# A change to a kernel

A Trainium2 kernel in raw Bass. Each change is traced through the code before it is run; then its result is given, and at the end why.

## The inputs

From the reference program:

~~~python
kernel_name = 'mk_gnn_ffn_d1_gnn_r32_d356f4'
~~~

The reference program's inputs, by name, type and shape:

~~~text
x: float32 [10000, 512]
src: int32 [10000]
dst: int32 [10000]
L0_gnn_W_self: float32 [3, 512, 512]
L0_gnn_W_neigh: float32 [3, 512, 512]
L0_gnn_b: float32 [3, 512]
L0_ffn_Wg: float32 [512, 8]
L0_ffn_W1: float32 [8, 512, 64]
L0_ffn_b1: float32 [8, 64]
L0_ffn_W2: float32 [8, 64, 512]
L0_ffn_b2: float32 [8, 512]
L0_ffn_ln_g: float32 [512]
L0_ffn_ln_b: float32 [512]
L0_ffn_out_g: float32 [512]
L0_ffn_out_b: float32 [512]
~~~

## The kernel

This version passes the check below. Parts that the changes do not touch are left out, as marked.

~~~python
from contextlib import ExitStack
import concourse.bass as bass
from concourse import mybir
ALU = mybir.AluOpType
ACT = mybir.ActivationFunctionType
AX = mybir.AxisListType
F32 = mybir.dt.float32
F16 = mybir.dt.float16
I32 = mybir.dt.int32
U32 = mybir.dt.uint32
P = 128
N = 10000
E = 10000
D = 512
KC = D // P
LAYERS = 3
EXPERTS = 8
HIDDEN = 64
EPT = P - 1
T = -(-E // EPT)
TN = -(-N // P)
NLAST = N - (TN - 1) * P
NP_, NF = 80, N // 80
# ... lines 24 to 33 stand in the diff
BIG = float(1 << 20)
LN_EPS = 1e-5
CARRY = 2.0 ** 14
WUP = 2.0 ** 12
LN_UP = 2.0 ** 10
H_UP = 2.0 ** 14
FF_UP = 2.0 ** 13
Y_LN, Y_H = 2.0 ** 8, 2.0 ** 13
ROOT_D = 22.63
class Tile:
    def __init__(self, U, j, k, run=0):
        self.U, self.j, self.k, self.run = U, j, k, run
    def __add__(self, n):
        return Tile(self.U, self.j, self.k + n, self.run)
    @property
    def t(self):
        return self.j * self.U + self.k
    @property
    def n(self):
        return self.t + self.run * T
    def slot(self, ring):
        return self.k % ring
    def landed(self, ring):
        before = self.run * ((T + ring - 1 - self.k % ring) // ring)
        return 16 * (self.j * (self.U // ring) + self.k // ring + 1 + before)
def run_steps(eng, U, tiles, stages, begin, end, run=0):
    offs = [o for o, _ in stages]
    first = U if min(offs) >= 0 else U * (-(-(2 - min(offs)) // U))
    last = first + (tiles - 1 - max(max(offs), 0) - first) // U * U
# ... lines 63 to 97 left out
    for sem, n in waits:
# ... lines 99 to 197 left out
def build(nc, x, src, dst, W_self, W_neigh, b, Wg, W1, b1, W2, b2, ln_g, ln_b, out_g, out_b, out):
    with ExitStack() as ctx:
        def sb(name, shape, dt=F32):
            return ctx.enter_context(nc.sbuf_tensor(name, shape, dt))
        def ps(name, shape, dt=F32):
            return ctx.enter_context(nc.psum_tensor(name, shape, dt))
        def sem(name):
            return ctx.enter_context(nc.semaphore(name))
        def dram(name, shape, dt):
            return nc.dram_tensor(name, shape, dt)
        Yd = [dram(f"y_rows{l}", [N, 2 * D], F16) for l in range(LAYERS)]
        Sd0 = dram("self_rows0", [N, D], F32)
        Sd = [None] + [dram(f"self_rows{l}", [SLOTS, D], F32) for l in (1, 2)]
        info = dram("node_info", [N, 2], F32)
        table = dram("slot_table", [SLOTS, 2], F32)
        NAMES = ["n0", "s0", "n1", "s1", "n2", "s2", "w1", "w2"]
        WT = {n: sb(f"w_{n}", [P, 2, KC, D], F16) for n in NAMES}
        wg16 = sb("wg16", [P, KC, 2 * EXPERTS], F16)
        b2s = sb("b2s", [3 * EXPERTS, D], F16)
        raw = sb("raw", [P, 2, KC, D])
        sq = sb("sq", [P, KC, D])
        ups = sb("ups", [P, 16])
        downs = sb("downs", [P, 16])
        nrm = sb("nrm", [P, 16])
        cmax = sb("cmax", [P, 16])
        bias = sb("bias", [P, LAYERS, D])
        b1b = sb("b1b", [P, D])
        ogb = sb("ogb", [P, D])
        obb = sb("obb", [P, D])
        wgr = sb("wgr", [P, KC, EXPERTS])
        wgs = sb("wgs", [P, KC, EXPERTS])
        bgb = sb("bgb", [P, EXPERTS])
        b2r = sb("b2r", [3 * EXPERTS, D])
        b2h = sq[0:3 * EXPERTS, 3, 0:D // 2].bitcast(F16)
        sqb2 = sb("sqb2", [EXPERTS, D])
        rowmask = sb("rowmask", [3 * EXPERTS, 1])
        gcol = sb("gcol", [P, KC])
        bcol = sb("bcol", [P, KC])
        bmat = sb("bmat", [P, KC, P])
        small = sb("small", [P, 16])
        ones = sb("ones", [P, P])
        iden = sb("iden", [P, P])
        iden16 = sb("iden16", [P, P], F16)
# ... lines 241 to 246 stand in the diff
        node_no = sb("node_no", [NP_, NF])
        tile128 = sb("tile128", [P, 1])
        rowval = sb("rowval", [P, 1])
        halfpow = sb("halfpow", [P, 2])
        mhalf2 = sb("mhalf2", [P, 2])
        expo = sb("expo", [P, 1], U32)
        colT = sb("colT", [P, T])
        srcT = sb("srcT", [P, T], U32)
        pinT = sb("pinT", [P, T], U32)
        poutT = sb("poutT", [P, T], U32)
        invdeg = sb("invdeg", [P, T])
        invs = sb("invs", [P, LAYERS, T])
        area = sb("area", [P, 12288])
        G = [sb(f"G{i}", [P, 2 * D], F16) for i in range(2)]
        G += [area[:, 22 * D + D * i:23 * D + D * i].bitcast(F16) for i in range(GRING - 2)]
        Sm = [sb(f"Sm{i}", [P, P], F16) for i in range(GRING)]
        Sl = [sb(f"Sl{i}", [P, D]) for i in range(2)]
        X = [sb(f"X{i}", [P, D]) for i in range(2)]
        R = [sb(f"R{i}", [P, D]) for i in range(2)]
        RR = [sb(f"RR{i}", [P, D]) for i in range(2)]
        junk = sb("junk", [P, D])
        HH = [sb(f"HH{i}", [P, 2, D], F16) for i in range(2)]
        HT = [sb(f"HT{i}", [P, 2, KC, P], F16) for i in range(2)]
        YB = [sb(f"YB{i}", [P, 2 * D], F16) for i in range(2)]
        SB = [sb(f"SB{i}", [P, D]) for i in range(2)]
        idx = [[sb(f"idx{a}{i}", [P, 1], U32) for i in range(GRING if a == 0 else 2)] for a in range(3)]
        ss = sb("ss", [P, 2])
        ssm = sb("ssm", [P, 2])
        scl = sb("scl", [P, 2])
        st6 = sb("st6", [P, 6])
        mv = sb("mv", [P, 2, 2])
        gi = sb("gi", [P, 2, 8], U32)
        gv = sb("gv", [P, 2, 40])
        wv = sb("wv", [P, 2, EXPERTS])
        nmr = sb("nmr", [P, 2])
        vinv = sb("vinv", [P, 2])
        c2row = sb("c2row", [2, P], F16)
        b1s = sb("b1s", [2, D], F16)
        b1h = sq[0:2, 3, 0:D // 2].bitcast(F16)
        psA = [ps(f"psA{i}", [P, D]) for i in range(2)]
        psT = [ps(f"psT{i}", [P, 2, KC, P], F16) for i in range(2)]
        psY = [ps(f"psY{i}", [P, D]) for i in range(2)]
        psS = [ps(f"psS{i}", [P, D]) for i in range(2)]
        s_const = sem("s_const")
        s_constv = sem("s_constv")
        s_wload = [sem(f"s_wload{i}") for i in range(2)]
        s_free = sem("s_free")
        s_ranks = sem("s_ranks")
        s_sq = sem("s_sq")
        s_sqb = sem("s_sqb")
        s_cn = sem("s_cn")
        s_cmax = sem("s_cmax")
        s_nrm = sem("s_nrm")
        s_scale = sem("s_scale")
        s_whi = sem("s_whi")
        s_wlo = sem("s_wlo")
        s_bload = sem("s_bload")
        s_dv = sem("s_dv")
        s_pl = sem("s_pl")
        s_bm = sem("s_bm")
        s_ffb = sem("s_ffb")
        s_wgain = sem("s_wgain")
        s_epad = sem("s_epad")
        s_eload = sem("s_eload")
        s_tab = sem("s_tab")
        s_tabp = sem("s_tabp")
        s_infoz = sem("s_infoz")
        s_sc = [sem(f"s_scat{i}") for i in range(2)]
        s_nload = sem("s_nload")
        s_tload = sem("s_tload")
        s_tinit = sem("s_tinit")
        s_scat_in = sem("s_scat_in")
        s_scat_cp = sem("s_scat_cp")
        s_tables = sem("s_tables")
        def view(at, parts, n, dt=F32):
            v = area[0:parts, at:at + n]
            return v if dt is F32 else v.bitcast(dt)
        eDi, eNi, eSi = (view(P * i, T, EPT, I32) for i in range(3))
        eD, eN, eL, eCS, eEX, eM, eT1 = (view(P * (3 + i), T, P) for i in range(7))
        eCOL, eSLOT, eDEG, eDST, eSRC, eSC = (view(P * (10 + i), T, P) for i in range(6))
        pm_row = view(P * 16, 1, P)
        pm_col = view(P * 17, T, 2)
        dstT = view(P * 18, P, 80, U32)
        infoT = view(P * 19, P, 160).rearrange("p (t two) -> p t two", two=2)
        cpI = [view(P * (21 + i), P, 8, U32) for i in range(2)]
        cpV = [view(P * (21 + i) + 16, P, 16).rearrange("p (t two) -> p t two", two=2) for i in range(2)]
        zero = view(P * 23, NP_, 2 * NF)
        tinit = view(P * 25, T, 2 * P).rearrange("p (k two) -> p k two", two=2)
        stot = view(P * 27, T, 1)
        smat = view(P * 28, T, NP_)
        iu = view(P * 29, T, 2 * T)
        NB = 0
        nI = view(NB, NP_, 2 * NF).rearrange("p (k two) -> p k two", two=2)
        nZ, nCZ, nR, nSL, nDG = (view(NB + P * (2 + i), NP_, NF) for i in range(5))
        Fj = view(NB + P * 7, NP_, T)
        S1 = view(NB + P * 8, NP_, T)
        slotT = view(P * 9, P, 80, U32)
        ndT = view(P * 10, P, 160).rearrange("p (t two) -> p t two", two=2)
# ... lines 345 to 355 left out
        ctx.enter_context(nc.allow_non_contiguous_dma(reason="the layernorm's gain and bias, as columns"))
# ... lines 357 to 370 left out
        FH = [rawf[:, D * (2 + i):D * (3 + i)].bitcast(F16).rearrange("p (a n) -> p a n", a=2) for i in range(2)]
        FT = [rawf[:, D * (4 + i):D * (5 + i)].bitcast(F16).rearrange("p (a c n) -> p a c n", a=2, c=KC)
              for i in range(2)]
        W24 = [sb(f"W24_{i}", [P, 3 * EXPERTS], F16) for i in range(2)]
        WTT = [sb(f"WTT{i}", [3 * EXPERTS, P], F16) for i in range(2)]
# ... lines 376 to 388 left out
        psW = psS[1][:, :].bitcast(F16)
# ... lines 390 to 398 left out
        def _(sp):
# ... lines 400 to 406 left out
            sp.dma_start(info.rearrange("(p k) two -> p (k two)", p=NP_), zero).then_inc(s_tinit, 16)
            sp.dma_start(table.rearrange("(p k) two -> p k two", p=T), tinit).then_inc(s_tinit, 16)
# ... lines 409 to 439 left out
            def load_x(t):
                after(sp, s.rr, (t + -1).n)
                rows = P if not (isinstance(t.t, int) and t.t == TN - 1) else NLAST
                sp.dma_start(X[t.slot(2)][0:rows, :], x[bass.ds(t.t * P, rows), :]).then_inc(s.x[t.slot(2)], 16)
            def store(t):
# ... lines 445 to 447 left out
                sp.dma_start(Yd[0][bass.ds(t.t * P, rows), :], YB[t.slot(2)][0:rows, :]).then_inc(s.ys[t.slot(2)], 16)
                sp.wait_ge(s.sev, (t + 1).n)
                sp.dma_start(Sd0[bass.ds(t.t * P, rows), :], SB[t.slot(2)][0:rows, :]).then_inc(s.s2[t.slot(2)], 16)
# ... lines 451 to 453 left out
            for l in (1, 2):
# ... lines 455 to 459 left out
                def load_self(t, s=s, l=l):
                    after(sp, s.r, (t + -1).n)
                    sp.dma_start(Sl[t.slot(2)][:, :], Sd[l - 1][bass.ds(t.t * P, P), :]).then_inc(s.xs[t.slot(2)], 16)
                def store_self(t, s=s, l=l):
                    sp.wait_ge(s.sev, (t + 1).n)
                    sp.dma_start(Sd[l][bass.ds(t.t * P, P), :], SB[t.slot(2)][:, :]).then_inc(s.s2[t.slot(2)], 16)
# ... lines 466 to 472 left out
            def load_self3(t):
                after(sp, s.r, (t + -1).n)
                sp.dma_start(Sl[t.slot(2)][:, :], Sd[2][bass.ds(t.t * P, P), :]).then_inc(s.xs[t.slot(2)], 16)
            run_tiles(sp, 8, T, [(6, load_self3)], 2)
        @block.gpsimd
        def _(pool):
            node_limit = pool.alloc_register("node_limit")
            slot_limit = pool.alloc_register("slot_limit")
            pool.reg_mov(node_limit, N - 1)
            pool.reg_mov(slot_limit, SLOTS - 1)
            n = [0]
            def link(ins):
                n[0] += 1
                ins.then_inc(s_pl, 1)
                pool.wait_ge(s_pl, n[0])
            pool.memset(ones[:, :], 1.0).then_inc(s_const, 1)
            link(pool.memset(iden[:, :], 0.0))
            link(pool.affine_select(out=iden[:, :], in_=iden[:, :], compare_op=ALU.not_equal, fill=1.0, base=0,
                                    pattern=[[-1, P]], channel_multiplier=1))
            link(pool.memset(upper[:, :], 1.0))
            link(pool.affine_select(out=upper[:, :], in_=upper[:, :], compare_op=ALU.is_gt, fill=0.0, base=0,
                                    pattern=[[1, P]], channel_multiplier=-1))
            link(pool.iota(iota_i[:, 0:P], [[1, P]], base=0, channel_multiplier=0))
            link(pool.iota(iota_i[:, P:2 * P], [[EPT, P]], base=0, channel_multiplier=0))
            link(pool.iota(iota_i[:, 2 * P:2 * P + EPT], [[1, EPT]], base=1, channel_multiplier=EPT))
            link(pool.iota(iota_i[:, 3 * P - 1:3 * P], [[1, 1]], base=0, channel_multiplier=P))
            link(pool.iota(node_no_i[:, :], [[1, NF]], base=0, channel_multiplier=NF))
            link(pool.memset(rowval[:, :], 1.0))
            link(pool.memset(rowval[0:1, :], CARRY))
            link(pool.memset(halfpow[:, 0:1], 0.5))
            link(pool.memset(halfpow[:, 1:2], -0.5))
            link(pool.memset(mhalf2[:, :], -0.5))
            link(pool.memset(rowmask[:, :], 1.0))
            pool.memset(rowmask[0:1, :], 1.0).then_inc(s_const, 1)
            def columns(index, value, to, limit, rows, i, at, count, copied):
                pool.tensor_copy(cpI[i][0:rows, 0:count], index[0:rows, bass.ds(at, count)]).then_inc(s_scat_cp, 1)
                pool.tensor_copy(cpV[i][0:rows, 0:count, :], value[0:rows, bass.ds(at, count), :]
                                 ).then_inc(s_scat_cp, 1)
                hold(pool, s_const, (s_scat_cp, copied))
                for k in range(count):
                    pool.indirect_dma_start(
                        to[:, :], bass.IndirectOffsetOnAxis(ap=cpI[i][0:rows, k:k + 1], axis=0),
                        cpV[i][0:rows, k, :], None, bounds_check=limit, oob_is_err=False).then_inc(s_sc[i], 16)
            def largest_norm(m):
                pool.wait_ge(s_cmax, m + 1)
# ... lines 518 to 529 stand in the diff
                after(pool, s.rr, (t + -1).n)
                pool.tensor_tensor(scl[:, t.slot(2):t.slot(2) + 1], ssm[:, t.slot(2):t.slot(2) + 1],
# ... lines 532 to 539 stand in the diff
                pool.dma_start(nI, info.rearrange("(p k) two -> p k two", p=NP_)).then_inc(s_nload, 16)
            def slot_columns(t):
# ... lines 542 to 548 stand in the diff
                for i in range(2):
                    pool.wait_ge(s_sc[i], 1280)
                pool.dma_start(tI, table.rearrange("(p k) two -> p k two", p=T)).then_inc(s_tload, 16)
            run_plan(pool, 2, TN, [(3, dev0)],
                     [(WSTEP(m) + 2, largest_norm, m) for m in range(N_FIRST, len(NAMES))]
                     + [(STEP_GATE + 2, largest_norm, CG), (STEP_INFO, info_done, None),
                        (STEP_SCATTER, slot_columns_in, None), (STEP_SCATTER + 20, slot_columns_done, None)],
                     [(0, STEP_INFO, info_columns), (STEP_SCATTER, STEP_SCATTER + 20, slot_columns)])
            pool.wait_ge(s_tables, 1)
            for l in (1, 2, 3):
                s = ph[l]
                U = 4
                last = ph[l - 1]
                tiles = TN if l == 1 else T
                for i in range(2):
                    pool.wait_ge(last.ys[i], (2 if l == 3 else 1) * 16 * ((tiles + 1 - i) // 2))
                    if l == 1:
                        pool.wait_ge(last.s2[i], 16 * ((tiles + 1 - i) // 2))
                def gather(t, s=s, l=l):
                    i = t.slot(GRING)
                    after(pool, s.agg, (t + (1 - GRING)).n)
                    pool.tensor_copy(idx[0][i][:, :], srcT[:, bass.ds(t.t, 1)]).then_inc(s.idx, 1)
                    hold(pool, s_const, (s.idx, (t + 1).n))
                    pool.indirect_dma_start(G[i][:, :], None, Yd[l - 1][:, :],
                                            bass.IndirectOffsetOnAxis(ap=idx[0][i][:, 0:1], axis=0),
                                            bounds_check=node_limit, oob_is_err=False).then_inc(s.g[i], 16)
                def by_node(t, s=s, l=l):
                    i = t.slot(2)
                    own = Tile(t.U, t.j, t.k)
# ... lines 578 to 582 left out
                    pool.tensor_copy(idx[1][i][:, :], pinT[:, bass.ds(t.t, 1)]).then_inc(done, 1)
                    to, frm = (Sl[i], Sd0) if l == 1 else (X[i], x)
                    hold(pool, s_const, (done, (own + 1).n))
                    pool.indirect_dma_start(to[:, :], None, frm[:, :],
                                            bass.IndirectOffsetOnAxis(ap=idx[1][i][:, 0:1], axis=0),
                                            bounds_check=node_limit, oob_is_err=False
# ... lines 589 to 597 left out
                def put_y(t, s=s, l=l):
                    i = t.slot(2)
                    if not (isinstance(t.t, int) and t.t < 2):
                        pool.wait_ge(s.ys[i], (t + -2).landed(2))
                    pool.tensor_copy(idx[2][i][:, :], poutT[:, bass.ds(t.t, 1)]).then_inc(s.idx_out, 1)
                    hold(pool, s_const, (s.idx_out, (t + 1).n), (s.yhi, (t + 1).n), (s.ylo, (t + 1).n))
                    pool.indirect_dma_start(Yd[l][:, :], bass.IndirectOffsetOnAxis(ap=idx[2][i][:, 0:1], axis=0),
                                            YB[i][:, :], None, bounds_check=node_limit, oob_is_err=False
# ... lines 606 to 621 left out
            def xob(t):
                t = own(t)
                pool.wait_ge(f3.y, (t + 1).n)
                pool.tensor_tensor(X2[t.slot(8)], X2[t.slot(8)], obb[:, :], ALU.add).then_inc(f3.xob, 1)
# ... lines 626 to 641 left out
            def put_out(t):
                t = own(t)
                i = t.slot(2)
                if not (isinstance(t.t, int) and t.t < 2):
                    pool.wait_ge(f3.out[i], (t + -2).landed(2))
                pool.tensor_copy(idx[2][i][:, :], poutT[:, bass.ds(t.t, 1)]).then_inc(f3.idx, 1)
                hold(pool, s_const, (f3.idx, (t + 1).n), (f3.o, (t + 1).n))
                pool.indirect_dma_start(out[:, :], bass.IndirectOffsetOnAxis(ap=idx[2][i][:, 0:1], axis=0),
                                        OUT[i], None, bounds_check=node_limit, oob_is_err=False
# ... lines 651 to 656 left out
        def _(act):
            act.wait_ge(s_bload, 16 * 12)
            def squares(m):
                name = NAMES[m]
                act.wait_ge(s_wload[m % 2], 64 * (m // 2 + 1))
                if name == "w1":
                    act.wait_ge(s_wgain, 1)
# ... lines 664 to 671 left out
            def gate_squares():
                act.wait_ge(s_wgain, 2)
# ... lines 674 to 676 left out
            for m in range(N_FIRST):
# ... lines 678 to 685 left out
            def yhi(t, l):
# ... lines 687 to 689 left out
                if not (isinstance(t.t, int) and t.t < 2):
                    act.wait_ge(s.ys[i], (t + -2).landed(2))
                k = Y_LN / (WUP * LN_UP) if l == 0 else Y_H / (WUP * H_UP)
                act.activation(YB[i][:, 0:D], psY[i][:, :], ACT.Copy, scale=k).then_inc(s.yhi, 1)
            rest = range(N_FIRST, len(NAMES))
# ... lines 695 to 697 left out
            def carry_hi(t, l):
# ... lines 699 to 704 left out
                act.wait_ge(s.g[o], nxt.landed(GRING))
# ... lines 706 to 723 left out
            def first_carry(l):
                act.wait_ge(ph[l].g[0], Tile(GRING, 0, 0, l - 1).landed(GRING))
# ... lines 726 to 763 left out
                act.activation(gv[:, i, 9:10], gv[:, i, 8:9], ACT.Tanh, scale=0.5).then_inc(f3.th, 1)
            def fhi(t):
                t = own(t)
                i = t.slot(2)
                act.wait_ge(f3.hs, (t + 1).n)
                after(act, f3.th2, (t + -1).n)
                act.activation(FH[i][:, 0, :], HS[i], ACT.Copy, scale=ups[:, CB:CB + 1]).then_inc(f3.hhi, 1)
            def thc(t):
                t = own(t)
                i = t.slot(2)
                act.wait_ge(f3.th2, (t + 1).n)
                after(act, f3.cmb, (t + -1).n)
                act.activation(WTT[i][:, :], psW[0:24, 0:P], ACT.Copy).then_inc(f3.wtt, 1)
                act.activation(FT[i], psH[:, :, :, :], ACT.Copy).then_inc(f3.thc, 1)
            run_tiles(act, 8, T, [(0, txc), (4, lambda t: carry_hi(t, 3)), (-1, gelu), (-1, gate),
                                  (4, lambda t: relu(t, 3)), (-2, fhi), (2, yf), (2, xhi), (-3, thc)], 2)
        @block.vector
        def _(dve):
            n = [0]
            def link(ins):
                n[0] += 1
                ins.then_inc(s_dv, 1)
                dve.wait_ge(s_dv, n[0])
            dve.memset(eDi, -1).then_inc(s_epad, 1)
            dve.memset(eNi, -1).then_inc(s_epad, 1)
            dve.memset(eSi, 0).then_inc(s_epad, 1)
            dve.memset(zero, 0.0).then_inc(s_infoz, 1)
            link(dve.memset(tinit[:, :, 0:1], BIG))
            dve.memset(tinit[:, :, 1:2], 1.0).then_inc(s_infoz, 1)
# ... lines 793 to 798 stand in the diff
            link(dve.tensor_copy(node_no[:, :], node_no_i[:, :]))
            link(dve.tensor_reduce(small[0:24, 0:1], iden[0:24, 8:16], AX.X, ALU.add))
            dve.tensor_scalar(rowmask[:, :], small[0:24, 0:1], -1.0, 1.0, ALU.mult, ALU.add).then_inc(s_constv, 1)
            def scales(c, k):
                dve.wait_ge(s_nrm, k)
                if c == C["w1"]:
                    link(dve.tensor_reduce(small[:, 2:3], b1b[:, :], AX.X, ALU.max, apply_absolute_value=True))
                    link(dve.tensor_scalar(nrm[:, c:c + 1], small[:, 2:3], 1.0 / 32, nrm[:, c:c + 1], ALU.mult, ALU.max))
                bits = nrm[:, c:c + 1].bitcast(U32)
                link(dve.tensor_scalar(expo[:, :], bits, 0x7F800000, None, ALU.bitwise_and))
                link(dve.tensor_scalar(downs[:, c:c + 1], expo[:, :].bitcast(F32), 0.5 / WUP, None, ALU.mult))
                link(dve.tensor_scalar(ups[:, c:c + 1].bitcast(U32), expo[:, :], 0x7F800000, None, ALU.bitwise_xor))
                return dve.tensor_scalar(ups[:, c:c + 1], ups[:, c:c + 1], WUP, None, ALU.mult)
            dve.wait_ge(s_eload, 96)
            r1 = slice(0, EPT)
            link(dve.tensor_copy(eD[:, r1], eDi))
            link(dve.tensor_copy(eN[:, r1], eNi))
            link(dve.tensor_copy(eSRC[:, 1:P], eSi))
            link(dve.memset(eSRC[:, 0:1], 0.0))
            link(dve.tensor_tensor(eL[:, r1], eD[:, r1], eN[:, r1], ALU.not_equal))
            link(dve.tensor_tensor_scan(eCS[:, r1], ones[0:T, r1], eL[:, r1], 0.0, ALU.mult, ALU.add))
            link(dve.tensor_copy(stot, eCS[:, EPT - 1:EPT]))
            link(dve.tensor_tensor(eEX[:, r1], eCS[:, r1], eL[:, r1], ALU.subtract))
            link(dve.tensor_scalar(eT1[:, r1], eEX[:, r1], stot, None, ALU.is_lt))
            link(dve.scalar_tensor_tensor(eCOL[:, 1:P], eEX[:, r1], 1.0, eT1[:, r1], ALU.add, ALU.mult))
            link(dve.tensor_copy(eCOL[:, 0:1], eCOL[:, 1:2]))
            link(dve.tensor_tensor(eM[:, r1], eL[:, r1], edge_no[0:T, :], ALU.mult))
            link(dve.memset(eSC[:, 0:1], 0.0))
            link(dve.tensor_tensor_scan(eSC[:, 1:P], eM[:, r1], eM[:, r1], 0.0, ALU.max, ALU.max))
# ... lines 828 to 838 left out
            link(dve.tensor_scalar(eSLOT[:, :], eCOL[:, :], tile128[0:T, 0:1], None, ALU.add))
            link(dve.scalar_tensor_tensor(eDST[:, 1:P], eD[:, r1], -BIG, eL[:, r1], ALU.add, ALU.mult))
            link(dve.memset(eDST[:, 0:1], 0.0))
            dve.tensor_scalar(eDST[:, :], eDST[:, :], BIG, None, ALU.add).then_inc(s_tab, 1)
            dve.wait_ge(s_tabp, 3)
            link(dve.memset(dstT[:, 79:80].bitcast(I32), int(BIG)))
            link(dve.memset(infoT[:, 79:80, :], 0.0))
            link(dve.tensor_copy(colT[:, :], psA[1][:, 0:T]))
            link(dve.tensor_copy(infoT[:, 0:T, 0], psA[1][:, T:2 * T]))
            link(dve.tensor_copy(infoT[:, 0:T, 1], psA[1][:, 2 * T:3 * T]))
            link(dve.tensor_copy(dstT[:, 0:T], psA[1][:, 3 * T:4 * T]))
# ... lines 850 to 853 left out
            dve.tensor_scalar(small[:, 0:1], ones[:, 0:1], 1.0, None, ALU.mult).then_inc(s_bm, 1)
# ... lines 855 to 868 left out
            def gain():
# ... lines 870 to 873 left out
                link(dve.tensor_tensor(b1b[:, :], psA[1][:, :], b1b[:, :], ALU.add))
# ... lines 875 to 877 left out
                dve.tensor_scalar(small[:, 0:1], ones[:, 0:1], 1.0, None, ALU.mult).then_inc(s_wgain, 1)
                for c in range(KC):
                    link(dve.tensor_scalar(wgs[:, c, :], wgr[:, c, :], gcol[:, c:c + 1], None, ALU.mult))
                dve.tensor_scalar(small[:, 0:1], ones[:, 0:1], 1.0, None, ALU.mult).then_inc(s_wgain, 1)
# ... lines 882 to 885 left out
            def gate_parts():
# ... lines 887 to 891 left out
                link(dve.tensor_scalar(small[:, 3:4], nrm[:, c1:c1 + 1], ROOT_D, small[:, 2:3], ALU.mult, ALU.add))
                link(dve.tensor_scalar(small[:, 3:4], small[:, 3:4], 1.0, None, ALU.max))
                link(dve.tensor_scalar(expo[:, :], small[:, 3:4].bitcast(U32), 0x7F800000, None, ALU.bitwise_and))
# ... lines 895 to 902 left out
                link(dve.scalar_tensor_tensor(b1s[:, :], sq[0:2, 1, :], iden[0:2, 1:2], sq[0:2, 2, :], ALU.mult, ALU.add))
# ... lines 904 to 916 left out
                link(dve.tensor_scalar(small[0:24, 4:5], rowmask[:, 0:1], -1.0, 1.0, ALU.mult, ALU.add))
                link(dve.scalar_tensor_tensor(b2s[:, :], lo24, small[0:24, 4:5], hi24, ALU.mult, ALU.add))
            for m in range(N_FIRST):
# ... lines 920 to 925 left out
            def stats0(t):
                i = t.slot(2)
                dve.wait_ge(s.x[i], t.landed(2))
# ... lines 929 to 934 left out
                dve.tensor_scalar(ssm[:, i:i + 1], mv[:, i, 1:2], LN_EPS, None, ALU.add).then_inc(s.ss, 1)
# ... lines 936 to 950 left out
                after(dve, s.sp, (t + -1).n)
                dve.tensor_copy(HT[i][:, :, :, :], psT[i][:, :, :, :]).then_inc(s.ht, 1)
            def ylo(t, l):
                s = ph[l]
                i = t.slot(2)
                dve.wait_ge(s.yhi, (t + 1).n)
                k = Y_LN / (WUP * LN_UP) if l == 0 else Y_H / (WUP * H_UP)
                dve.scalar_tensor_tensor(YB[i][:, D:2 * D], psY[i][:, :], k, YB[i][:, 0:D], ALU.mult, ALU.subtract
                                         ).then_inc(s.ylo, 1)
            def sev(t, l):
                s = ph[l]
                i = t.slot(2)
                dve.wait_ge(s.sp, (t + 1).n)
                if not (isinstance(t.t, int) and t.t < 2):
                    dve.wait_ge(s.s2[i], (t + -2).landed(2))
                c = C[f"s{l}"]
                dve.scalar_tensor_tensor(SB[i][:, :], psS[i][:, :], downs[:, c:c + 1], bias[:, l, :],
                                         ALU.mult, ALU.add).then_inc(s.sev, 1)
            def unplaced_nodes():
                link(dve.tensor_scalar(smat, ones[0:T, 0:NP_], stot, None, ALU.mult))
                link(dve.tensor_copy(iu[:, 0:T], iden[0:T, 0:T]))
                link(dve.tensor_copy(iu[:, T:2 * T], upper[0:T, 0:T]))
                dve.wait_ge(s_nload, 16)
                link(dve.tensor_scalar(nZ, nI[:, :, 0], 0.0, None, ALU.is_equal))
                link(dve.tensor_tensor_scan(nCZ, ones[0:NP_, 0:NF], nZ, 0.0, ALU.mult, ALU.add))
                dve.tensor_copy(small[0:NP_, 5:6], nCZ[:, NF - 1:NF]).then_inc(s_tab, 1)
            def node_ranks():
                dve.wait_ge(s_tabp, 4)
                link(dve.tensor_copy(small[0:NP_, 6:7], psA[1][0:NP_, 0:1]))
                link(dve.tensor_scalar(S1, psA[1][0:NP_, 1:1 + T], 1.0, None, ALU.add))
                link(dve.tensor_tensor(Fj, iota127[0:NP_, 0:T], psA[1][0:NP_, 1 + T:1 + 2 * T], ALU.subtract))
                link(dve.tensor_tensor(nR, nCZ, nZ, ALU.subtract))
                dve.tensor_scalar(nR, nR, small[0:NP_, 6:7], None, ALU.add).then_inc(s_ranks, 1)
                dve.wait_ge(s_ranks, 1)
            def free_slots(t):
                for c in range(5):
                    at = bass.ds((t + -STEP_SLOTS).t * 5 + c, 1)
                    dve.scalar_tensor_tensor(junk[0:NP_, c * T:(c + 1) * T], Fj, nR[:, at], S1, ALU.is_le, ALU.mult,
                                             accum_out=nSL[:, at]).then_inc(s_free, 1)
            def slots_by_node():
                dve.wait_ge(s_free, NF)
                link(dve.tensor_tensor(nSL, nSL, nR, ALU.add))
                link(dve.tensor_tensor(nSL, nSL, nZ, ALU.mult))
                link(dve.tensor_tensor(nSL, nSL, nI[:, :, 0], ALU.add))
                dve.tensor_scalar(nDG, nI[:, :, 1], 1.0, None, ALU.max).then_inc(s_tab, 1)
            def slots_turned():
                dve.wait_ge(s_tabp, 5)
                link(dve.tensor_copy(slotT[0:NF, :], psA[1][0:NF, 0:NP_]))
                link(dve.tensor_copy(ndT[0:NF, :, 0], psA[1][0:NF, NP_:2 * NP_]))
                dve.tensor_copy(ndT[0:NF, :, 1], psA[1][0:NF, 2 * NP_:3 * NP_]).then_inc(s_scat_in, 1)
            def slot_table_loaded():
                dve.wait_ge(s_tload, 16)
                link(dve.tensor_copy(tA, tI[:, :, 0]))
                dve.tensor_copy(tB, tI[:, :, 1]).then_inc(s_tab, 1)
            def tables():
                dve.wait_ge(s_tabp, 6)
                link(dve.tensor_copy(permf, psA[1][:, 0:T]))
                link(dve.tensor_copy(degf, psA[1][:, T:2 * T]))
                link(dve.tensor_copy(poutT[:, :], permf))
                link(dve.scalar_tensor_tensor(pinT[:, :], permf, float(N), permf, ALU.is_lt, ALU.mult))
                link(dve.reciprocal(invdeg[:, :], degf))
                for l in range(LAYERS):
                    c = C[f"n{l}"]
                    link(dve.tensor_scalar(invs[:, l, :], invdeg[:, :], downs[:, c:c + 1],
                                           WUP / (Y_LN if l == 0 else Y_H), ALU.mult, ALU.mult))
                dve.tensor_scalar(small[:, 0:1], ones[:, 0:1], 1.0, None, ALU.mult).then_inc(s_tables, 1)
            rest = range(N_FIRST, len(NAMES))
            run_plan(dve, 2, TN,
                     [(2, norm0), (0, lambda t: ylo(t, 0)), (1, lambda t: turn(t, 0)), (3, stats0),
                      (0, lambda t: sev(t, 0))],
                     [(WSTEP(m) + 2, weight_norm, m) for m in rest] + [(WSTEP(m) + 3, weight_scale, m) for m in rest]
                     + [(WSTEP(m) + 4, weight_lo, m) for m in rest]
                     + [(WSTEP(C["w1"]), gain, None), (STEP_GATE + 2, gate_norm, None),
                        (STEP_GATE + 3, gate_parts, None), (STEP_SLOTS - 2, unplaced_nodes, None),
                        (STEP_SLOTS, node_ranks, None), (STEP_SLOTS + NF // 5, slots_by_node, None),
                        (STEP_SCATTER - 1, slots_turned, None), (STEP_TABLES, slot_table_loaded, None),
                        (STEP_TABLES + 2, tables, None)],
                     [(STEP_SLOTS, STEP_SLOTS + NF // 5, free_slots)])
            def one_hot(t, l):
# ... lines 1030 to 1036 stand in the diff
                i, o = t.slot(2), (t + 1).slot(GRING)
                if isinstance(t.t, int) and t.t == T - 1:
                    return
                dve.wait_ge(s.chi, (t + 1).n - t.run)
                dve.scalar_tensor_tensor(G[o][0:1, D:2 * D], psA[0 if l == 3 else i][0:1, :], 1.0 / CARRY,
                                         G[o][0:1, 0:D], ALU.mult, ALU.subtract).then_inc(s.clo, 1)
            def combine(t, l):
                s = ph[l]
                i = t.slot(2)
                if l == 1:
                    dve.wait_ge(s.x[i], t.landed(2))
                else:
                    dve.wait_ge(s.xs[i], Tile(t.U, t.j, t.k, l - 2).landed(2))
                dve.wait_ge(s.agg, (t + 1).n)
                after(dve, s.rr, (t + -1).n)
                dve.scalar_tensor_tensor(R[i][:, :], psA[0 if l == 3 else i][:, :], invs[:, l - 1, bass.ds(t.t, 1)],
                                         Sl[i][:, :], ALU.mult, ALU.add).then_inc(s.r, 1)
            def sum_squares(t, l):
                s = ph[l]
                i = t.slot(2)
                dve.wait_ge(s.r, (t + 1).n)
                dve.scalar_tensor_tensor(junk[:, :], R[i][:, :], 0.0, R[i][:, :], ALU.max, ALU.mult,
                                         accum_out=ss[:, i:i + 1]).then_inc(s.dv2, 1)
            def sum_floor(t, l):
                s = ph[l]
                i = t.slot(2)
                dve.wait_ge(s.dv2, (t + 1).n)
                after(dve, s.sc, (t + -1).n)
                up = 1.0 if l == 3 else H_UP ** -2
# ... lines 1066 to 1080 left out
            def x2(t):
# ... lines 1082 to 1085 left out
                dve.wait_ge(s.xg[i], t.landed(2))
                after(dve, f3.o, (t + -7).n)
                dve.scalar_tensor_tensor(X2[q], RR[i][:, :], scl[:, i:i + 1], X[i][:, :], ALU.mult, ALU.add
# ... lines 1089 to 1097 left out
            def x2_eps(t):
# ... lines 1099 to 1102 left out
                dve.tensor_scalar(vv[:, i, 0:1], mv3[:, i, 1:2], LN_EPS, None, ALU.add).then_inc(f3.epsx, 1)
# ... lines 1104 to 1108 left out
            def inner_var(t):
# ... lines 1110 to 1112 left out
                dve.tensor_scalar(vv[:, i, 1:2], vinv[:, i:i + 1], mv3[:, i, 1:2], LN_EPS, ALU.mult, ALU.add
# ... lines 1114 to 1133 left out
            def logits(t):
                t = own(t)
                dve.wait_ge(f3.pre, (t + 1).n)
                dve.scalar_tensor_tensor(wsc[:, t.slot(2), :], psG[:, 0:EX_], downs[:, CG:CG + 1], bgb[:, :],
                                         ALU.mult, ALU.add).then_inc(f3.logit, 1)
# ... lines 1139 to 1157 left out
            def first_hot(t):
# ... lines 1159 to 1161 left out
                dve.tensor_scalar(gv[:, i, 16:24], iota_row[:, 0:8], gv[:, i, 10:11], None, ALU.is_equal
                                  ).then_inc(f3.hot1, 1)
            def both_hot(t):
# ... lines 1165 to 1167 left out
                dve.scalar_tensor_tensor(gv[:, i, 24:32], iota_row[:, 0:8], gv[:, i, 11:12], gv[:, i, 16:24],
                                         ALU.is_equal, ALU.add).then_inc(f3.hot2, 1)
# ... lines 1170 to 1175 left out
            def confidences(t):
# ... lines 1177 to 1181 left out
                dve.scalar_tensor_tensor(wv[:, i, :], gv[:, i, 32:40], gv[:, i, 9:10], gv[:, i, 24:32],
                                         ALU.mult, ALU.add).then_inc(f3.w, 1)
# ... lines 1184 to 1203 left out
            def zf(t):
# ... lines 1205 to 1207 left out
                dve.scalar_tensor_tensor(Z[i], psO[:, :], downs[:, FINAL:FINAL + 1], YF[q], ALU.mult, ALU.add
# ... lines 1209 to 1217 left out
            def z_eps(t):
# ... lines 1219 to 1222 left out
                dve.tensor_scalar(zv[:, i:i + 1], zm[:, i, 1:2], LN_EPS, None, ALU.add).then_inc(f3.zv, 1)
# ... lines 1224 to 1228 left out
            def result(t):
# ... lines 1230 to 1232 left out
                dve.wait_ge(f3.zr, (t + 1).n)
                dve.wait_ge(f3.xob, (t + 1).n)
                if not (isinstance(t.t, int) and t.t < 2):
                    dve.wait_ge(f3.out[i], (t + -2).landed(2))
                dve.scalar_tensor_tensor(OUT[i], Z[i], zr[:, i:i + 1], X2[t.slot(8)], ALU.mult, ALU.add
                                         ).then_inc(f3.o, 1)
            run_tiles(dve, 8, T, [
                (2, outer_bias), (-5, result), (3, x2), (2, inner_factor), (-1, logits), (3, x2_stats),
                (4, lambda t: carry_lo(t, 3)), (-1, largest), (4, lambda t: combine(t, 3)), (-1, largest_index),
                (3, x2_mean_var), (-1, gap), (-1, index_float), (4, lambda t: sum_squares(t, 3)), (-1, first_hot),
                (3, x2_eps), (-4, zf), (-1, both_hot), (3, x2_inverse), (6, lambda t: one_hot(t, 3)),
                (-4, z_stats), (-1, hot_difference), (3, inner_var), (4, lambda t: sum_floor(t, 3)), (-2, flo),
                (-4, z_mean_var), (-1, confidences), (2, xlo), (-4, z_eps), (-1, conf_hi), (-4, z_gain),
                (-1, conf_lo)], 2)
        @block.tensor
        def _(pe):
            pe.wait_ge(s_const, 1)
            pe.wait_ge(s_constv, 1)
            def tp(o, i, rows):
                return pe.transpose(o, i, iden[0:rows, 0:rows])
            pe.wait_ge(s_tab, 1)
            tp(psA[1][0:1, 0:T], pm_col[:, 0:1], T).then_inc(s_tabp, 1)
            pe.wait_ge(s_tab, 2)
            tp(psA[1][0:T, 0:1], pm_row[0:1, 0:T], 1).then_inc(s_tabp, 1)
            pe.wait_ge(s_tab, 3)
            for k, a in enumerate((eCOL, eSLOT, eDEG, eDST, eSRC)):
                mm = tp(psA[1][:, k * T:(k + 1) * T], a, T)
            mm.then_inc(s_tabp, 1)
            pe.wait_ge(s_bm, 1)
            def bias_products():
                m = C["w1"]
                pe.wait_ge(s_ranks, 1)
                pe.wait_ge(s_wload[m % 2], 64 * (m // 2 + 1))
                for c in range(KC):
                    mm = pe.matmul(psA[1][:, :], bmat[:, c, :], raw[:, m % 2, c, :], start=(c == 0), stop=(c == KC - 1))
                mm.then_inc(s_ffb, 1)
                pe.wait_ge(s_cmax, m)
                for c in range(KC):
                    mm = pe.matmul(psA[0][:, 0:EX_], bmat[:, c, :], wgr[:, c, :], start=(c == 0), stop=(c == KC - 1))
                mm.then_inc(s_ffb, 1)
            def square_sums(m):
                name = NAMES[m]
                pe.wait_ge(s_sq, m + 1)
                after(pe, s_cmax, m)
                for c in range(KC):
                    mm = pe.matmul(psA[0][:, :], ones[:, :], sq[:, c, :], start=(c == 0),
                                   stop=(c == KC - 1 and name != "w2"))
                if name == "w2":
                    pe.wait_ge(s_sqb, 1)
                    mm = pe.matmul(psA[0][:, :], ones[0:EX_, :], sqb2[:, :], start=False, stop=True)
                mm.then_inc(s_cn, 1)
            def gate_sums():
                pe.wait_ge(s_sq, 9)
                pe.wait_ge(s_cmax, 8)
                for c in range(KC):
                    mm = pe.matmul(psA[0][:, 0:EX_], ones[:, :], sq[:, 0, EX_ * c:EX_ * (c + 1)], start=(c == 0),
                                   stop=(c == KC - 1))
                mm.then_inc(s_cn, 1)
            def counts_before():
                pe.wait_ge(s_tab, 4)
                pe.matmul(psA[1][0:NP_, 0:1], upper[0:NP_, 0:NP_], small[0:NP_, 5:6], start=True, stop=True)
                pe.matmul(psA[1][0:NP_, 1:1 + 2 * T], smat, iu, start=True, stop=True).then_inc(s_tabp, 1)
            def turn_nodes():
                pe.wait_ge(s_tab, 5)
                for k, a in enumerate((nSL, node_no[:, :], nDG)):
                    mm = tp(psA[1][0:NF, k * NP_:(k + 1) * NP_], a, NP_)
                mm.then_inc(s_tabp, 1)
            def turn_slots():
                pe.wait_ge(s_tab, 6)
                tp(psA[1][:, 0:T], tA, T)
                tp(psA[1][:, T:2 * T], tB, T).then_inc(s_tabp, 1)
            for m in range(N_FIRST):
                square_sums(m)
            pe.wait_ge(s_wlo, N_FIRST)
            def turn(t, l):
                s = ph[l]
                i = t.slot(2)
                pe.wait_ge(s.hhi, (t + 1).n)
                pe.wait_ge(s.hlo, (t + 1).n)
                after(pe, s.ht, (t + -1).n)
                for a in range(2):
                    for c in range(KC):
                        mm = pe.transpose(psT[i][:, a, c, :], HH[i][:, a, c * P:(c + 1) * P], iden16[:, :])
                mm.then_inc(s.tr, 1)
            def neigh(t, l):
                s = ph[l]
                i = t.slot(2)
                pe.wait_ge(s.ht, (t + 1).n)
                after(pe, s.ylo, (t + -1).n)
                products(pe, psY[i][:, :], HT[i], WT[f"n{l}"]).then_inc(s.y, 1)
            def own(t, l):
                s = ph[l]
# ... lines 1325 to 1327 left out
            run_plan(pe, 2, TN, [(0, lambda t: neigh(t, 0)), (1, lambda t: turn(t, 0)), (0, lambda t: own(t, 0))],
                     [(WSTEP(m) + 1, square_sums, m) for m in range(N_FIRST, len(NAMES))]
                     + [(WSTEP(C["w1"]) - 1, bias_products, None), (STEP_GATE + 1, gate_sums, None),
                        (STEP_SLOTS - 1, counts_before, None), (STEP_SCATTER - 2, turn_nodes, None),
                        (STEP_TABLES + 1, turn_slots, None)])
            pe.wait_ge(s_wlo, len(NAMES))
            pe.wait_ge(s_tables, 1)
            def aggregate(t, l):
# ... lines 1336 to 1338 left out
                pe.wait_ge(s.g[g], t.landed(GRING))
# ... lines 1340 to 1347 left out
                pe.matmul(acc, Sm[g][:, :], G[g][:, 0:D], start=True, stop=False)
                pe.matmul(acc, Sm[g][:, :], G[g][:, D:2 * D], start=False, stop=True).then_inc(s.agg, 1)
# ... lines 1350 to 1416 left out
~~~

## The check

Each version is built for the chip and then run in the instruction-level simulator with its race detector on. The run must end, and the outputs must be finite and agree with the reference within bounds. A version can fail by a data race, a semaphore race, a deadlock, NaN or inf, wrong values, a read of memory that it has not written, or a refusal by the build. The simulator fills memory that was never written with NaN and refuses most reads of bytes that still belong to an earlier tile. The race detector takes semaphore waits and drains, with what follows from them, as order. Queue order serves between TensorE's matmuls and transposes, except in the row-tile case below; on another engine it does not order a compute instruction's write after an earlier compute instruction's read, whatever the distance. It also counts as data races, when nothing orders them, two engines on one PSUM bank and 32-partition quadrant, reads included; two matmuls from different row tiles of one tiling mode into one bank and quadrant; and two Pool instructions in which different Q7 cores both read or both write the same 16 partitions, the cores being counted from each operand's start partition. A wait on an engine's compute instruction covers its earlier compute instructions. Most reads of SBUF or PSUM bytes last written under another tensor's name are refused, padding included.

## Change 1, to the kernel above

~~~diff
--- before.py
+++ after.py
@@ -24,10 +24,10 @@
 SLOTS = T * P
 N_FIRST = 2
 STEP_GATE = 26
-STEP_INFO = 12
-STEP_SLOTS = 16
-STEP_SCATTER = 44
-STEP_TABLES = 67
+STEP_INFO = 16
+STEP_SLOTS = 20
+STEP_SCATTER = 48
+STEP_TABLES = 71
 def WSTEP(m):
     return 2 + 4 * (m - N_FIRST)
 GRING = 4
@@ -241,6 +241,7 @@
         upper = sb("upper", [P, P])
         iota_i = sb("iota_i", [P, 3 * P], I32)
         iota_row = sb("iota_row", [P, P])
+        iota16 = sb("iota16", [P, P], F16)
         iota127 = sb("iota127", [P, P])
         edge_no = sb("edge_no", [P, EPT])
         node_no_i = sb("node_no_i", [NP_, NF], I32)
@@ -518,12 +519,9 @@
                 pool.tensor_tensor(nrm[:, m:m + 1], cmax[:, m:m + 1], halfpow[:, 0:1], ALU.pow).then_inc(s_nrm, 1)
             pool.wait_ge(s_tinit, 32)
             pool.wait_ge(s_scat_in, 1)
-            for g in range(4):
-                if g >= 2:
-                    pool.wait_ge(s_sc[g % 2], 128 * (g // 2))
+            for g in range(2):
                 columns(dstT, infoT, info, node_limit, P, g % 2, 8 * g, 8, 2 * (g + 1))
-                if g < N_FIRST:
-                    largest_norm(g)
+                largest_norm(g)
             s = ph[0]
             def dev0(t):
                 pool.wait_ge(s.ss, (t + 1).n)
@@ -532,8 +530,8 @@
                                    halfpow[:, 1:2], ALU.pow).then_inc(s.sc, 1)
             def info_columns(t):
                 i = t.slot(2)
-                pool.wait_ge(s_sc[i], (t + -2).landed(2) * 4 + 256)
-                columns(dstT, infoT, info, node_limit, P, i, t.t * 4 + 32, 4, t.t * 2 + 10)
+                pool.wait_ge(s_sc[i], (t + -2).landed(2) * 4 + 128)
+                columns(dstT, infoT, info, node_limit, P, i, t.t * 4 + 16, 4, t.t * 2 + 6)
             def info_done():
                 for i in range(2):
                     pool.wait_ge(s_sc[i], 640)
@@ -542,7 +540,7 @@
                 g = t + -STEP_SCATTER
                 i = t.slot(2)
                 pool.wait_ge(s_sc[i], (g + -2).landed(2) * 4 + 640)
-                columns(slotT, ndT, table, slot_limit, NF, i, g.t * 4, 4, g.t * 2 + 34)
+                columns(slotT, ndT, table, slot_limit, NF, i, g.t * 4, 4, g.t * 2 + 38)
             def slot_columns_in():
                 pool.wait_ge(s_scat_in, 2)
             def slot_columns_done():
@@ -793,6 +791,7 @@
             dve.wait_ge(s_const, 2)
             link(dve.tensor_copy(iden16[:, :], iden[:, :]))
             link(dve.tensor_copy(iota_row[:, :], iota_i[:, 0:P]))
+            link(dve.tensor_copy(iota16[:, :], iota_i[:, 0:P]))
             link(dve.tensor_copy(iota127[:, :], iota_i[:, P:2 * P]))
             link(dve.tensor_copy(edge_no[:, :], iota_i[:, 2 * P:2 * P + EPT]))
             link(dve.tensor_copy(tile128[:, :], iota_i[:, 3 * P - 1:3 * P]))
@@ -1030,7 +1029,7 @@
                 s = ph[l]
                 i = t.slot(GRING)
                 after(dve, s.agg, (t + (1 - GRING)).n)
-                dve.tensor_scalar(Sm[i][:, :], iota_row[:, :], colT[:, bass.ds(t.t, 1)], rowval[:, 0:1],
+                dve.tensor_scalar(Sm[i][:, :], iota16[:, :], colT[:, bass.ds(t.t, 1)], rowval[:, 0:1],
                                   ALU.is_equal, ALU.mult).then_inc(s.smat, 1)
             def carry_lo(t, l):
                 s = ph[l]
~~~

### Trace

1. The hunks, in order.
   - Hunk 1: `STEP_INFO` 12→16, `STEP_SLOTS` 16→20, `STEP_SCATTER` 44→48, `STEP_TABLES` 67→71. `STEP_GATE` stays 26 and `WSTEP` is untouched. All engines' plan entries keyed on these move.
   - Hunk 2: new SBUF tensor `iota16`, [128,128] fp16, 256 bytes per partition.
   - Hunk 3: the opening scatter on Pool runs two groups instead of four, without the `s_sc` wait for g >= 2. `largest_norm(g)` loses its condition.
   - Hunk 4: `info_columns` changes its wait base 256→128, column base 32→16 and copy count base 10→6.
   - Hunk 5: `slot_columns` changes its copy count base 34→38.
   - Hunk 6: Vector writes `iota16` from `iota_i[:, 0:P]`.
   - Hunk 7: `one_hot` reads `iota16` instead of `iota_row`.

2. Do the info columns still cover all 80? T = ceil(10000/127) = 79, and `dstT` has 80 columns. The opening groups cover 0..7 and 8..15. `(0, STEP_INFO, info_columns)` gives trips 0..15 of 4 columns at `t.t * 4 + 16`: trip 0 takes 16..19, trip 7 takes 44..47, trip 15 takes 76..79. All 80 are covered once.

3. Do the `s_sc` values agree? Each opening group adds 8*16 = 128 to its own semaphore.
   - Trip 0 has (t-2).landed(2) = 0 and waits for 128, the value after the opening group.
   - Trip 2 has landed 16 and waits for 64+128 = 192, which is 128 plus trip 0's four DMAs.
   - Trip 14 waits for 7*64+128 = 576, and the total after it is 640.

   `info_done` waits for 640 on both semaphores. Each reuse of `cpI[i]` and `cpV[i]` therefore waits for the full count of its earlier DMAs. The removed wait belonged only to groups 2 and 3, so its removal leaves nothing open.

4. Do the `s_scat_cp` values agree? Each call adds 2. The opening calls hold at 2 and 4. Info trip 0 holds at 6 and trip 15 at 36. Slot trip 0 holds at `g.t * 2 + 34+4` = 38 and slot trip 19 at 76. The slot DMAs bring each `s_sc` from 640 to 640+10*64 = 1280, which is what `slot_columns_done` waits for. Exact.

5. `largest_norm(g)` for g = 0, 1: the old condition `g < N_FIRST` with N_FIRST = 2 admitted the same two, after the same two column groups. The order is the same on the printed lines.

6. Is `iota16` written and legal? The write is linked, after `dve.wait_ge(s_const, 2)` and beside `iota_row`, whose source has the same completion guarantee. `iota_i` is int32 with values 0..127, which fp16 holds exactly. `one_hot` compares on the fp32 datapath against `colT` and multiplies by `rowval`; the two pointer scalars are both fp32, as the Trainium skill's page on DVE scalar operands requires (two pointer scalars share a dtype), and the stream may be fp16. The values 1 and 16384 fit fp16 output. `iota_row` is still written and still read by `first_hot`. Growth is 256 bytes per partition; the total cannot be formed from the printed lines.

7. Now the moved steps, against the unmoved ones. NAMES gives w1 index 6 and w2 index 7. `WSTEP(6)` = 2+4*4 = 18. The PE plan entries near there:
   - `(WSTEP(C["w1"]) - 1, bias_products, None)` at step 17, unmoved;
   - `(WSTEP(6)+1, square_sums, 6)` at step 19, unmoved;
   - `(STEP_SLOTS - 1, counts_before, None)`, formerly 15, now 19.

   The relative order of `bias_products` and `counts_before` on PE is thus reversed.

8. Does either wait on the other's results? `bias_products` begins with `pe.wait_ge(s_ranks, 1)`. The only printed increment of `s_ranks` is in Vector's `node_ranks`: `dve.tensor_scalar(nR, nR, small[0:NP_, 6:7], None, ALU.add).then_inc(s_ranks, 1)`. `node_ranks` begins with `dve.wait_ge(s_tabp, 4)`.

9. Who takes `s_tabp` to 4? Before the plan, PE increments it three times: for the `pm_col` transpose, the `pm_row` transpose and the five edge transposes. The fourth is in `counts_before`: `pe.matmul(psA[1][0:NP_, 1:1 + 2 * T], smat, iu, ...).then_inc(s_tabp, 1)`. Later ones are in `turn_nodes` (step 46) and `turn_slots` (step 72), both later on PE.

10. By hand, old version: PE at 15 runs `counts_before`, s_tabp = 4; Vector at 16 runs `node_ranks`, s_ranks = 1; PE at 17 passes its wait. New version: PE reaches step 17 with s_tabp = 3 and s_ranks = 0 and stops in `pe.wait_ge(s_ranks, 1)`. `counts_before` at step 19 sits behind it in PE's stream. Vector at step 20 would stop at `s_tabp` 4. The cycle is PE step 17 → Vector `node_ranks` → PE step 19 → PE step 17.

11. Could something break the cycle? Vector's `gain` at step 18 consumes `psA[1]` from `bias_products`; its waits are left out, but they can only stop Vector sooner. The body of `run_plan` is also left out; every entry carries a step number, and the working dependencies (15, 16, 17) fit execution by step. Each engine runs its own stream and a blocked wait holds what follows, so no timing can rescue PE.

12. The other moved entries, briefly. `unplaced_nodes` at 18 needs `s_nload` from `info_done` at 16, in order. `free_slots` runs 20..44, 25 trips of 5 = 125 = NF, and `slots_by_node` at 45 waits for 125. `turn_nodes` at 46, `slots_turned` at 47 and `slot_columns_in` at 48 are in order. The slot scatter spans 48..67, `slot_columns_done` is at 68, `slot_table_loaded` at 71, `turn_slots` at 72 and `tables` at 73, below TN = 79. Parities are kept, each shift being 4.

13. Weighing: the scatter counts, the coverage and the fp16 iota all close. The one fault is that `bias_products` stayed at step 17 while the chain that feeds `s_ranks` moved to steps 19 and 20. It holds on every schedule and is met at about the seventeenth node tile, before any output is written. The forecast is a hang, with PE waiting for `s_ranks` and Vector unable to supply it.

Verdict before the run: it deadlocks (chance of passing: 3 in 100).

### Result

The version deadlocked.

~~~text
DeadlockException: Deadlock detected!
simulate(): machine quiescent with 6 timeline(s) still parked — deadlock:
  Core 0: DVE waits for ACT, ACT waits for PE, PE waits for DVE.
  The program has branches, so an instruction said to be still to come may never run.
  Core 0: DVE is stuck at I-5268 (TensorScalarPtr, kernel.py:957): p0_yhi (Sem149) is 17 and must be >= 18. ACT I-3363 (Activation, kernel.py:691) would add 1, but comes 1 instruction after I-3362, where ACT is stuck; 13 more instructions would add to it.
  Core 0: ACT is stuck at I-3362 (EventSemaphore, just before kernel.py:691): p0_y (Sem148) is 17 and must be >= 18. PE I-9983 (Matmult, kernel.py:395) would add 1, but comes 21 instructions after I-9960, where PE is stuck; 19 more instructions would add to it.
  Core 0: PE is stuck at I-9960 (EventSemaphore, just before kernel.py:1266): s_ranks (Sem105) is 0 and must be >= 1. DVE I-5384 (TensorScalarPtr, kernel.py:982) would add 1, but comes 69 instructions after I-5268, where DVE is stuck.
  Core 0: PL is stuck at I-1171 (RegisterAlu, just before kernel.py:529): p0_var_eps (Sem141) is 20 and must be >= 21. DVE I-5280 (TensorScalarPtr, kernel.py:934) would add 1, but comes 8 instructions after I-5268, where DVE is stuck; 26 more instructions would add to it.
  Core 0: SP is stuck at I-277 (EventSemaphore, just before kernel.py:449): p0_yhi (Sem149) is 17 and must be >= 18. ACT I-3363 (Activation, kernel.py:691) would add 1, but comes 1 instruction after I-3362, where ACT is stuck; 13 more instructions would add to it.
~~~

## Trying a fix

Steps 8 to 10 found this: PE I-9960 waits on `s_ranks` 0, needing 1 from DVE I-5384. Repair: guard `psA[1]` in its new order, `bias_products`, `gain`, `counts_before`, by moving the guard to `counts_before`, on `s_wgain` 1.

~~~diff
--- before.py
+++ after.py
@@ -1261,5 +1261,4 @@
             def bias_products():
                 m = C["w1"]
-                pe.wait_ge(s_ranks, 1)
                 pe.wait_ge(s_wload[m % 2], 64 * (m // 2 + 1))
                 for c in range(KC):
@@ -1290,4 +1289,5 @@
             def counts_before():
                 pe.wait_ge(s_tab, 4)
+                pe.wait_ge(s_wgain, 1)
                 pe.matmul(psA[1][0:NP_, 0:1], upper[0:NP_, 0:NP_], small[0:NP_, 5:6], start=True, stop=True)
                 pe.matmul(psA[1][0:NP_, 1:1 + 2 * T], smat, iu, start=True, stop=True).then_inc(s_tabp, 1)
~~~

At step 17 `psA[1]` is free, since PE has passed `s_bm`. `gain` at 18 reads it before raising `s_wgain`; `counts_before` at 19 then overwrites it, and `node_ranks` follows at 20, so every wait points backward. Left-out lines of `gain`, or scratch whose users changed order, could still hide a second fault. The printed orders close, so passing is likely. Chance of passing: 85 in 100.

The patched version passed the check.

The pass confirms that with both edits the cycle is gone; neither was tested alone, and the patched version was not run on a chip. The patch cures the fault and keeps every moved step. "every wait points backward" reaches too far: the waits at the head of `gain` and the body of `run_plan` are left out, so that was a guess. That `psA[1]` is free after `s_bm` also rests on left-out lines, since the read of the `eSRC` transpose is not printed.

## Why change 1 failed

The deciding rule comes from the code and the message: an engine parked in a wait cannot run the later instruction on which that wait depends. In the passing kernel the order 15, 16, 17 met the wait, which kept `bias_products` from overwriting `psA[1]` before `node_ranks` had read it. The cycle is in the program itself, so a chip would hang as well (not run).

The trace in hindsight. The trace's forecast was right, and by the real cause. Steps 7 to 10 decided it.

Step 10 is loose in one place: "Vector at step 20 would stop at `s_tabp` 4". Vector stops at step 17, in `ylo`. The dependency through `node_ranks` is real, but the reported loop closes through ACT.

Step 11 rested on the left-out body of `run_plan`. The result supports execution by step number, since PE parks with 17 products done.

The patched version keeps the changed scatter counts and `iota16`, so its pass raised nothing against steps 2 to 6, though no run tested those hunks alone. The trace named no second fault, and none showed.

To carry over. When some steps of a shared plan move and others stay, follow every semaphore wait between a moved and an unmoved entry, across the engines and through the tile stages between them, and check that its signal does not depend on later work of the waiting engine. If such a wait guarded a shared buffer and the order of its users is reversed, the new order needs a guard in the other direction, unless another wait already gives it.
